# Start-up reordering of the fused two-layer graph kernel: load order and queues, first-pair transposes, weight sums and adjacency preparation moved into the step schedule

A Trainium2 kernel in Tile, reviewed for correctness before it was run.

## The reference

~~~python
import numpy as np
import jax
import jax.numpy as jnp
def _softmax(x, axis=-1):
    return jax.nn.softmax(x, axis=axis)
def _gelu(x):
    return jax.nn.gelu(x, approximate=True)
def _silu(x):
    return jax.nn.silu(x)
def _sigmoid(x):
    return jax.nn.sigmoid(x)
def _layernorm(x, axis=-1, eps=1e-5):
    m = jnp.mean(x, axis=axis, keepdims=True)
    v = jnp.var(x, axis=axis, keepdims=True)
    return (x - m) / jnp.sqrt(v + eps)
def _scatter_add(tgt, idx, src, axis=0):
    return tgt.at[idx].add(src)
def _segment_sum(src, seg, n):
    return jax.ops.segment_sum(src, seg, n)
kernel_name = 'mk_adj_resnorm_d2_adj_512_afa544'
def setup_inputs(seed: int = 0):
    np.random.seed(seed)
    _w = jnp.asarray
    def _rec_inputs():
        import jax
        import jax.numpy as jnp
        _gk = jax.random.key(seed)
        x = -0.0002928 + 1 * jax.random.normal(jax.random.fold_in(_gk, 1), (64, 256, 512), jnp.float32)
        _a = jax.random.bernoulli(jax.random.fold_in(_gk, 2), 0.125, (256, 256))
        _af = _a.astype(jnp.float32)
        adj = _af
        return x, adj
    x, adj = _rec_inputs()
    def _L0_gnn_setup():
        import jax, jax.numpy as jnp
        import numpy as np
        B, N, D, H = (4, 2048, 512, 8)
        HD = D // H
        key = jax.random.key(seed)
        ks = jax.random.split(key, 10)
        x = jax.random.normal(ks[0], (B, N, D), dtype=jnp.float32)
        adj = (jax.random.uniform(ks[1], (N, N)) < 0.1).astype(jnp.float32)
        s = 1.0 / np.sqrt(D)
        Wq = jax.random.normal(ks[2], (D, D), dtype=jnp.float32) * s
        Wk = jax.random.normal(ks[3], (D, D), dtype=jnp.float32) * s
        Wv = jax.random.normal(ks[4], (D, D), dtype=jnp.float32) * s
        Wo = jax.random.normal(ks[5], (D, D), dtype=jnp.float32) * s
        bq = jnp.zeros((D,), jnp.float32)
        bk = jnp.zeros((D,), jnp.float32)
        bv = jnp.zeros((D,), jnp.float32)
        bo = jnp.zeros((D,), jnp.float32)
        return {'x': x, 'adj': adj, 'Wq': Wq, 'bq': bq, 'Wk': Wk, 'bk': bk, 'Wv': Wv, 'bv': bv, 'Wo': Wo, 'bo': bo}
    _L0_gnn_all = _L0_gnn_setup()
    _L0_gnn_in = {k: v for k, v in _L0_gnn_all.items() if k in ('Wq', 'bq', 'Wk', 'bk', 'Wv', 'bv', 'Wo', 'bo', )}
    del _L0_gnn_all
    def _L1_gnn_setup():
        import jax, jax.numpy as jnp
        import numpy as np
        B, N, D, O = (8, 4096, 512, 512)
        key = jax.random.key(seed)
        k1, k2, k3, k4 = jax.random.split(key, 4)
        x = jax.random.normal(k1, (B, N, D), dtype=jnp.float32)
        adj = jax.random.uniform(k2, (N, N), dtype=jnp.float32)
        weight = jax.random.normal(k3, (D, O), dtype=jnp.float32) * 0.02
        bias = jax.random.normal(k4, (O,), dtype=jnp.float32) * 0.02
        return {'x': x, 'adj': adj, 'weight': weight, 'bias': bias}
    _L1_gnn_all = _L1_gnn_setup()
    _L1_gnn_in = {k: v for k, v in _L1_gnn_all.items() if k in ('weight', 'bias', )}
    del _L1_gnn_all
    return {
        "x": x,
        "adj": adj,
        "L0_gnn_Wq": _L0_gnn_in["Wq"],
        "L0_gnn_bq": _L0_gnn_in["bq"],
        "L0_gnn_Wk": _L0_gnn_in["Wk"],
        "L0_gnn_bk": _L0_gnn_in["bk"],
        "L0_gnn_Wv": _L0_gnn_in["Wv"],
        "L0_gnn_bv": _L0_gnn_in["bv"],
        "L0_gnn_Wo": _L0_gnn_in["Wo"],
        "L0_gnn_bo": _L0_gnn_in["bo"],
        "L1_gnn_weight": _L1_gnn_in["weight"],
        "L1_gnn_bias": _L1_gnn_in["bias"],
    }
def reference(x, adj, L0_gnn_Wq, L0_gnn_bq, L0_gnn_Wk, L0_gnn_bk, L0_gnn_Wv, L0_gnn_bv, L0_gnn_Wo, L0_gnn_bo, L1_gnn_weight, L1_gnn_bias):
    import jax
    import jax.numpy as jnp
    def _L0_gnn_ref(x, adj, Wq, bq, Wk, bk, Wv, bv, Wo, bo):
        import jax, jax.numpy as jnp
        import numpy as np
        B, N, D, H = (4, 2048, 512, 8)
        HD = D // H
        b, n, d = x.shape
        q = (x @ Wq + bq).reshape(b, n, H, HD)
        k = (x @ Wk + bk).reshape(b, n, H, HD)
        v = (x @ Wv + bv).reshape(b, n, H, HD)
        scores = jnp.einsum('bqhd,bkhd->bhqk', q, k) / jnp.sqrt(jnp.float32(HD))
        scores = scores + (1.0 - adj)[None, None, :, :] * -1000000000.0
        attn = jax.nn.softmax(scores, axis=-1)
        out = jnp.einsum('bhqk,bkhd->bqhd', attn, v).reshape(b, n, d)
        return out @ Wo + bo
    def _L1_gnn_ref(x, adj, weight, bias):
        import jax, jax.numpy as jnp
        import numpy as np
        B, N, D, O = (8, 4096, 512, 512)
        y = jnp.einsum('nm,bmd->bnd', adj, x)
        out = jnp.einsum('bnd,do->bno', y, weight) + bias
        return out
    x = _layernorm(x + _L0_gnn_ref(x, adj, L0_gnn_Wq, L0_gnn_bq, L0_gnn_Wk, L0_gnn_bk, L0_gnn_Wv, L0_gnn_bv, L0_gnn_Wo, L0_gnn_bo), axis=-1)
    x = _layernorm(x + _L1_gnn_ref(x, adj, L1_gnn_weight, L1_gnn_bias), axis=-1)
    return x
~~~

## The kernel before

This version passed the check below.

~~~python
import math
from contextlib import ExitStack
import concourse.bass as bass
import concourse.tile as tile
from concourse import mybir
from concourse.masks import make_identity
F32 = mybir.dt.float32
AF = mybir.ActivationFunctionType
OP = mybir.AluOpType
AX = mybir.AxisListType
P = 128
H = 8
EPS = 1e-5
MASKED = -1000000000.0
RANGE = 1e15
def tile_adj_resnorm(tc, x, adj, wq, bq, wk, bk, wv, bv, wo, bo, w1, b1, out):
    good = fast(tc, x, adj, wq, bq, wk, bk, wv, bv, wo, bo, w1, b1, out)
    with tc.If(good < P):
        general(tc, x, adj, wq, bq, wk, bk, wv, bv, wo, bo, w1, b1, out)
def fast(tc, x, adj, wq, bq, wk, bk, wv, bv, wo, bo, w1, b1, out):
    nc = tc.nc
    B, N, D = x.shape
    HD = D // H
    DC = D // P
    NC = N // P
    NP = B // 2
    HF = D // 2
    assert B % 2 == 0 and D == 512 and N == 256 and HD == 64
    qscale = 1.0 / math.sqrt(HD)
    xc = x.rearrange("(t b) (c p) d -> t b c p d", b=2, p=P)
    xb = x.rearrange("(t b) (m i) (d q j) -> t d q i (b m) j", b=2, i=32, d=DC, q=4)
    xr = x.rearrange("(t b) (c p) d -> t p b c d", b=2, p=P)
    outr = out.rearrange("(t b) (c p) d -> t b p c d", b=2, p=P)
    ctx = ExitStack()
    pool = lambda name, bufs, **kw: ctx.enter_context(tc.tile_pool(name=name, bufs=bufs, **kw))
    cpool = pool("consts", 1)
    xpool = pool("xp", 1)
    two = pool("two", 2)
    rpool = pool("rp", 2)
    one = pool("one", 1)
    qk = pool("qk", 3)
    four = pool("four", 4)
    small = pool("small", 2)
    ps_at = pool("ps_at", 2, space=bass.MemoryType.PSUM)
    ps_mm = pool("ps_mm", 4, space=bass.MemoryType.PSUM)
    XC, R, XT, Q, K, V, E, SM, O, Y, ST = ({} for _ in range(11))
    def load_x(p, i):
        if p < NP:
            t = XC[p, i] = xpool.tile([P, D], F32, name=f"x{i}")
            if p == 0:
                nc.sync.dma_start(t, xc[p, i // NC, i % NC])
            else:
                for q in range(4):
                    nc.sync.dma_start(t[q * 32:(q + 1) * 32].rearrange("i (m j) -> i m j", j=32), xb[p, i, q])
    def load_r(p):
        if p < NP:
            R[p] = rpool.tile([P, 2, NC, D], F32, name="r")
            nc.sync.dma_start(R[p], xr[p])
    for i in range(4):
        load_x(0, i)
    ident = cpool.tile([P, P], F32, name="ident")
    make_identity(nc, ident)
    def weights(w, name, by_head=False):
        t = cpool.tile([P, 7, 2, HF], F32, name=name)
        b12 = one.tile([P, 2, HF], F32, name="b12")
        for to, k, n in ((b12, 0, 1), (t[:, 0], 0, 0), (t[:, 1], 1, 0), (t[:, 2], 1, 1)):
            quarter = w[k * HF:(k + 1) * HF, n * HF:(n + 1) * HF]
            if by_head:
                for a in range(2):
                    nc.sync.dma_start(to[:, a], quarter.rearrange("(h a i) e -> a h i e", h=4, a=2)[a])
            else:
                nc.sync.dma_start(to, quarter.rearrange("(c p) e -> p c e", p=P))
        return t, b12
    def weight_sums(t, b12):
        b11, b21, b22, t1, t2, t3, t4 = (t[:, i] for i in range(7))
        nc.vector.tensor_tensor(t1, b12, b11, op=OP.subtract)
        nc.vector.tensor_tensor(t2, b22, t1, op=OP.subtract)
        nc.vector.tensor_tensor(t3, b22, b12, op=OP.subtract)
        nc.vector.tensor_tensor(t4, b21, t2, op=OP.subtract)
    def by_partition(b, name):
        t = cpool.tile([P, DC], F32, name=name)
        nc.scalar.dma_start(t, b.rearrange("(c p) -> p c", p=P))
        return t
    def on_all(b, name):
        t = cpool.tile([P, D], F32, name=name)
        nc.scalar.dma_start(t, b.partition_broadcast(P))
        return t
    bq_s, bk_s = by_partition(bq, "bq"), by_partition(bk, "bk")
    bv_s = cpool.tile([P, DC], F32, name="bv")
    for d in range(DC):
        nc.scalar.dma_start(bv_s[:, d:d + 1], bv.rearrange("(g h a i u) -> g a h i u", h=4, a=2, i=32, u=1)[d // 2, d % 2])
    W = {}
    for name, w in (("v", wv), ("q", wq), ("k", wk)):
        W[name], b12 = weights(w, "w" + name)
        weight_sums(W[name], b12)
    adj_s = one.tile([P, NC, N], F32, name="rs")
    nc.scalar.dma_start(adj_s, adj.rearrange("(c p) m -> p c m", p=P))
    bo_s, b1_s = on_all(bo, "bo"), on_all(b1, "b1")
    load_r(0)
    load_r(1)
    ones = cpool.tile([P, 32], F32, name="ones")
    nc.gpsimd.memset(ones, 1.0)
    power = cpool.tile([P, 4], F32, name="power")
    nc.gpsimd.memset(power, -0.5)
    adjT = cpool.tile([P, NC, N], F32, name="adjT")
    pt = ps_mm.tile([P, NC, N], F32, name="mm")
    for mc in range(NC):
        for c in range(NC):
            nc.tensor.transpose(pt[:, mc, c * P:(c + 1) * P], adj_s[:, c, mc * P:(mc + 1) * P], ident)
    nc.vector.tensor_copy(adjT, pt)
    acc = cpool.tile([P, N // 32], F32, name="acc")
    square = one.tile([P, NC, N], F32, name="z")
    nc.vector.tensor_tensor(square, adj_s, adj_s, op=OP.mult)
    nc.vector.tensor_tensor(square, square, adj_s, op=OP.not_equal)
    nc.vector.memset(acc, 0.0)
    nc.vector.tensor_reduce(acc[:, 0:1], square, AX.XY, OP.max)
    nc.vector.tensor_scalar(acc, acc, RANGE * RANGE, None, op0=OP.mult)
    def weights_of_outputs():
        W["1"], b12 = weights(w1, "w1")
        weight_sums(W["1"], b12)
        W["o"], b12 = weights(wo, "wo", True)
        weight_sums(W["o"], b12)
        wide = one.tile([P, DC, P], F32, name="z")
        nc.vector.tensor_copy(wide, bv_s[:, :, None].to_broadcast([P, DC, P]))
        pm = ps_mm.tile([P, 2, HF], F32, name="mm")
        for n, blocks in enumerate(((W["o"][:, 0], W["o"][:, 1]), (b12, W["o"][:, 2]))):
            for d in range(DC):
                nc.tensor.matmul(pm[:, n, :], wide[:, d, :], blocks[d // 2][:, d % 2, :], start=d == 0,
                                 stop=d == DC - 1)
        nc.vector.tensor_tensor(bo_s, bo_s, pm.rearrange("p n e -> p (n e)"), op=OP.add)
    due = []
    def later(n, f, *args):
        due.append([n, f, args])
    def tick():
        for d in due:
            d[0] -= 1
        ready = [d for d in due if d[0] <= 0]
        due[:] = [d for d in due if d[0] > 0]
        for _, f, args in ready:
            f(*args)
    SEVEN = [("a11", 0, 0, True), ("a12", 1, 1, True), ("s2", 4, 0, False), ("s3", 5, 1, True),
             ("s1", 3, 0, False), ("a22", 6, 1, False), ("s4", 2, 0, False)]
    def row_sums(lo, hi, name):
        flat = lambda t: t.rearrange("p k b i -> p k (b i)")
        a11, a21, a12, a22 = flat(lo[:, 0]), flat(lo[:, 1]), flat(hi[:, 0]), flat(hi[:, 1])
        sums = one.tile([P, 3, 2, HF], F32, name=name)
        s1, s2, s4 = (sums[:, i] for i in range(3))
        for i, args in enumerate(((s1, a21, a22, OP.add), (s2, s1, a11, OP.subtract), (a21, a11, a21, OP.subtract),
                                  (s4, a12, s2, OP.subtract))):
            later(i + 1, nc.vector.tensor_tensor, *args)
        return dict(a11=a11, a12=a12, a22=a22, s1=s1, s2=s2, s3=a21, s4=s4)
    BANKS = {}
    def block_product(key, i, rows, w, weight_first):
        name, t, bank, begins = SEVEN[i]
        if begins:
            BANKS[key, bank] = ps_mm.tile([P, 2, HF], F32, name="mm")
        pm = BANKS[key, bank]
        left, right = (w[:, t], rows[name]) if weight_first else (rows[name], w[:, t])
        for j in range(2):
            for k in range(2):
                nc.tensor.matmul(pm[:, j, :], left[:, k, j * P:(j + 1) * P], right[:, k, :],
                                 start=begins and j == 0 and k == 0, stop=k == 1, skip_group_check=True)
        return pm
    def x_t(p, i):
        if i == 0:
            XT[p] = two.tile([P, NC, DC, 2, P], F32, name="xT")
        xs = XC.pop((p, i))
        if p == 0:
            pt = ps_mm.tile([P, DC, P], F32, name="mm")
            for d in range(DC):
                nc.tensor.transpose(pt[:, d, :], xs[:, d * P:(d + 1) * P], ident)
            nc.scalar.activation(XT[p][:, i % NC, :, i // NC, :], pt, AF.Copy)
        else:
            nc.vector.transpose(XT[p][:, :, i].rearrange("p c b i -> p b c i"),
                                xs.rearrange("p (b c i) -> p b c i", b=2, c=NC))
        load_x(p + 1, i)
    def x_sums(p, i):
        XT[p] = row_sums(XT[p][:, :, 0:2], XT[p][:, :, 2:4], "xs")
    def assembled(i, pm, out, first):
        half, chunk = ((0, 0), (0, 0), (0, 1), (1, 1), (1, 1), (0, 1), (1, 0))[i]
        to = out(half, chunk)
        if i in (0, 2, 3, 6):
            first(to, pm, half)
        else:
            nc.vector.tensor_tensor(to, to, pm, op=OP.add)
    def q_or_k(p, i, is_k):
        T, b = (K, bk_s) if is_k else (Q, bq_s)
        pm = block_product("qk"[is_k], i, XT[p], W["qk"[is_k]], True)
        def out(g, c):
            if (p, g) not in T:
                T[p, g] = qk.tile([P, NC, 2, 2, P], F32, name="kT" if is_k else "qT")
            return T[p, g][:, c].rearrange("p a b i -> p a (b i)")
        def first(to, pm, g):
            for a in range(2):
                nc.scalar.activation(to[:, a], pm[:, a], AF.Identity, bias=b[:, 2 * g + a:2 * g + a + 1])
        assembled(i, pm, out, first)
    def v_rows(p, i):
        pm = block_product("v", i, XT[p], W["v"], False)
        def out(g, c):
            if (p, g) not in V:
                V[p, g] = four.tile([P, NC, 2, HF], F32, name="v")
            return V[p, g][:, c]
        assembled(i, pm, out, lambda to, pm, g: nc.scalar.activation(to, pm, AF.Copy))
    def q_cols(p, i):
        q_or_k(p, i, False)
    def k_cols(p, i):
        q_or_k(p, i, True)
    UNITS = [(g, b) for g in range(2) for b in range(2)]
    def scores(p, u):
        g, b = UNITS[u]
        for kc in range(NC):
            sc = ps_at.tile([P, 2, 2, N], F32, name="at")
            for a in range(2):
                for s in range(2):
                    r = slice(s * HD, (s + 1) * HD)
                    nc.tensor.matmul(sc[:, s, a, :], K[p, g][r, kc, a, b, :], Q[p, g][r, :, a, b, :],
                                     start=True, stop=True)
            e = E[p, u, kc] = one.tile([P, 2, 2, N], F32, name=f"e{kc}")
            nc.scalar.activation(e, sc, AF.Exp, scale=qscale)
            later(1 + kc, masked, p, u, kc)
    def masked(p, u, kc):
        e = E[p, u, kc].rearrange("p s a n -> p (s a) n")
        nc.vector.tensor_tensor(e, e, adjT[:, kc:kc + 1, :].to_broadcast([P, 4, N]), op=OP.mult)
        if kc:
            later(1, summed, p, u)
    def summed(p, u):
        sm = SM[p, u] = one.tile([P, 2, 2, N], F32, name="sm")
        nc.vector.tensor_tensor(sm, E[p, u, 0], E[p, u, 1], op=OP.add)
    def values(p, u):
        g, b = UNITS[u]
        if (p, g) not in O:
            O[p, g] = four.tile([P, NC, 2, 2, P], F32, name="o")
        while (p, u) not in SM:
            tick()
        e = [E.pop((p, u, kc)) for kc in range(NC)]
        sm = SM.pop((p, u))
        at = ps_at.tile([P, 2, 2, N], F32, name="at")
        for a in range(2):
            for kc in range(NC):
                for h in range(4):
                    col = h * HD + a * 32
                    nc.tensor.matmul(at[h * 32:(h + 1) * 32, 0, a, :], V[p, g][:, kc, b, col:col + 32],
                                     e[kc][:, h % 2, h // 2, :], start=kc == 0, stop=kc == NC - 1)
        for h in range(4):
            nc.tensor.matmul(at[h * 32:(h + 1) * 32, 1, 0, :], ones, sm[:, h % 2, h // 2, :], start=True, stop=True)
        later(1, divided, p, u, at)
    def divided(p, u, at):
        g, b = UNITS[u]
        z = one.tile([P, N], F32, name="z")
        nc.vector.transpose(z, at[:, 1, 0, :])
        z1 = z.rearrange("p (j k) -> p j k", k=32)[:, :, 0]
        rz = small.tile([P, N // 32], F32, name="rz")
        nc.vector.reciprocal(rz, z1)
        rs = one.tile([P, N], F32, name="rs")
        nc.vector.transpose(rs, rz[:, :, None].to_broadcast([P, N // 32, 32]))
        nc.vector.tensor_tensor(O[p, g][:, :, :, b, :].rearrange("p c a i -> p a c i"),
                                at[:, 0].rearrange("p a (c i) -> p a c i", c=NC),
                                rs.rearrange("p (c i) -> p c i", c=NC)[:, None].to_broadcast([P, 2, NC, P]), op=OP.mult)
        seen = small.tile([P, N // 32], F32, name="seen")
        nc.gpsimd.tensor_tensor(seen, rz, z1, op=OP.add)
        nc.gpsimd.tensor_tensor(acc, acc, seen, op=OP.add)
        if u == 3:
            O[p] = row_sums(O.pop((p, 0)), O.pop((p, 1)), "ys")
    def biased(p, b, bias):
        nc.vector.tensor_tensor(R[p][:, b], R[p][:, b], bias[:, None, :].to_broadcast([P, NC, D]), op=OP.add)
    def with_bo(p, b):
        biased(p, b, bo_s)
    def stats(p, layer, b, c):
        if (p, layer) not in ST:
            ST[p, layer] = small.tile([P, 4, nc.vector.BN_AGGR_DIM], F32, name="mv")
        st = small.tile([P, nc.vector.BN_STATS_DIM], F32, name="st")
        nc.vector.bn_stats(st, R[p][:, b, c, :])
        nc.vector.bn_aggr(ST[p, layer][:, 2 * b + c, :], st)
    def rstd_of(p, layer):
        mv = ST[p, layer]
        ve = small.tile([P, 4], F32, name="ve")
        nc.vector.tensor_scalar(ve, mv[:, :, 1], EPS, None, op0=OP.add)
        rstd = ST[p, layer, "r"] = small.tile([P, 4], F32, name="rstd")
        nc.gpsimd.tensor_tensor(rstd, ve, power, op=OP.pow)
    def normed(p, layer):
        mv, rstd = ST.pop((p, layer)), ST.pop((p, layer, "r"))
        for b in range(2):
            for c in range(NC):
                i = 2 * b + c
                nc.vector.tensor_scalar(R[p][:, b, c, :], R[p][:, b, c, :], mv[:, i, 0:1], rstd[:, i:i + 1],
                                        op0=OP.subtract, op1=OP.mult)
            if layer:
                nc.sync.dma_start(outr[p, b], R[p][:, b])
        if layer:
            R.pop(p)
            load_r(p + 2)
    def onto_r(p, layer, i, rows, w):
        pm = block_product("r", i, rows, w, False)
        out = lambda half, c: R[p][:, :, c, half * HF:(half + 1) * HF]
        assembled(i, pm, out, lambda to, pm, half: nc.vector.tensor_tensor(to, to, pm, op=OP.add))
        if i >= 5:
            for b in range(2):
                stats(p, layer, b, 6 - i)
        if i == 6:
            rstd_of(p, layer)
            later(1, normed, p, layer)
    def o_proj(p, i):
        while p not in O:
            tick()
        onto_r(p, 0, i, O[p], W["o"])
    def adj_x(p, i):
        b, half = divmod(i, 2)
        if b == 0:
            Y[p, half] = four.tile([P, NC, 2, 2, P], F32, name="o")
        pm = ps_mm.tile([P, 2, N], F32, name="mm")
        for j in range(2):
            d = half * 2 + j
            for mc in range(NC):
                nc.tensor.matmul(pm[:, j, :], R[p][:, b, mc, d * P:(d + 1) * P], adjT[:, mc, :],
                                 start=mc == 0, stop=mc == NC - 1)
        nc.scalar.activation(Y[p, half][:, :, :, b, :].rearrange("p c j i -> p j c i"), pm.rearrange("p j (c i) -> p j c i", c=NC), AF.Copy)
        if half:
            later(1, biased, p, b, b1_s)
        if i == 3:
            Y[p] = row_sums(Y.pop((p, 0)), Y.pop((p, 1)), "ys")
    def last(p, i):
        onto_r(p, 1, i, Y[p], W["1"])
    def between(w):
        pre = [w + 1] if w + 1 < NP else []
        post = [w - 1] if w >= 1 else []
        a = lambda f, n, t: [(t, f, p, i) for p in pre for i in range(n)]
        z = lambda f, n, t: [(t, f, p, i) for p in post for i in range(n)]
        both = lambda m, n: [s for pair in zip(m, n) for s in pair] if m and n else m + n
        o, v, q, k = z(o_proj, 7, 1.72), a(v_rows, 7, 1.72), a(q_cols, 7, 1.72), a(k_cols, 7, 1.72)
        bo_steps = [(0.0, with_bo, w, b) for b in range(2) if 0 <= w < NP]
        x_steps = [(0.0, x_t, w + 2, i) for i in range(4) if w + 2 < NP]
        wk = both(z(last, 7, 1.72), k)
        return a(x_sums, 1, 0.0) + both(o, v) + q[:3] + z(adj_x, 4, 1.72) + q[3:5] + bo_steps + q[5:] + \
            wk[:2] + x_steps[:2] + wk[2:4] + x_steps[2:] + wk[4:]
    for i in range(4):
        x_t(0, i)
    for w in range(-1, NP + 1):
        steps = between(w)
        slots = [(f, w, u) for u in range(4) for f in (scores, values)] if 0 <= w < NP else []
        whole, done, n = sum(s[0] for s in steps), 0.0, len(slots)
        while steps or slots:
            if slots and done >= whole * (n - len(slots)) / n - 1e-6:
                f, p, u = slots.pop(0)
                f(p, u)
            elif steps:
                t, f, p, i = steps.pop(0)
                f(p, i)
                done += t
                tick()
            else:
                f, p, u = slots.pop(0)
                f(p, u)
                tick()
        if w == -1:
            weights_of_outputs()
    while due:
        tick()
    good = one.tile([P, N // 32], F32, name="good")
    nc.vector.tensor_scalar(good, acc, RANGE, None, op0=OP.is_le)
    least = one.tile([P, 1], F32, name="least")
    nc.vector.tensor_reduce(least, good, AX.X, OP.min)
    count = ps_mm.tile([P, 1], F32, name="mm")
    nc.tensor.matmul(count[0:32], ones, least, start=True, stop=True)
    n_good = one.tile([1, 1], mybir.dt.int32, name="n_good")
    nc.vector.tensor_copy(n_good, count[0:1])
    got = nc.values_load(n_good[0:1, 0:1], min_val=0, max_val=P,
                         skip_runtime_bounds_check_because="it counts partitions")
    ctx.close()
    return got
def general(tc, x, adj, wq, bq, wk, bk, wv, bv, wo, bo, w1, b1, out):
    nc = tc.nc
    B, N, D = x.shape
    DC, NC, G, HG = D // P, N // P, 2, H // 2
    xr = x.rearrange("b (c p) d -> b p c d", p=P)
    outr = out.rearrange("b (c p) d -> b p c d", p=P)
    with ExitStack() as ctx:
        cpool = ctx.enter_context(tc.tile_pool(name="g_consts", bufs=1))
        work = ctx.enter_context(tc.tile_pool(name="g_work", bufs=1))
        small = ctx.enter_context(tc.tile_pool(name="g_small", bufs=2))
        ps_sc = ctx.enter_context(tc.tile_pool(name="g_sc", bufs=1, space=bass.MemoryType.PSUM))
        ps_mm = ctx.enter_context(tc.tile_pool(name="g_mm", bufs=2, space=bass.MemoryType.PSUM))
        ident = cpool.tile([P, P], F32, name="g_ident")
        make_identity(nc, ident)
        def weights(w, name):
            t = cpool.tile([P, DC, D], F32, name=name)
            nc.sync.dma_start(t, w.rearrange("(c p) e -> p c e", p=P))
            return t
        def on_all(b, name):
            t = cpool.tile([P, D], F32, name=name)
            nc.sync.dma_start(t, b.partition_broadcast(P))
            return t
        def by_partition(b, name):
            t = cpool.tile([P, DC], F32, name=name)
            nc.sync.dma_start(t, b.rearrange("(c p) -> p c", p=P))
            return t
        wq_s, wk_s, wv_s = weights(wq, "g_wq"), weights(wk, "g_wk"), weights(wv, "g_wv")
        wo_s, w1_s = weights(wo, "g_wo"), weights(w1, "g_w1")
        bq_s, bk_s = by_partition(bq, "g_bq"), by_partition(bk, "g_bk")
        bv_s, bo_s, b1_s = on_all(bv, "g_bv"), on_all(bo, "g_bo"), on_all(b1, "g_b1")
        adj_s = cpool.tile([P, NC, N], F32, name="g_adj")
        nc.sync.dma_start(adj_s, adj.rearrange("(c p) m -> p c m", p=P))
        mask = cpool.tile([P, NC, N], F32, name="g_mask")
        nc.vector.tensor_scalar(mask, adj_s, -1.0, 1.0, op0=OP.mult, op1=OP.add)
        nc.vector.tensor_scalar(mask, mask, MASKED, None, op0=OP.mult)
        adjT = cpool.tile([P, NC, N], F32, name="g_adjT")
        pt = ps_mm.tile([P, NC, N], F32, name="g_mm")
        for mc in range(NC):
            for c in range(NC):
                nc.tensor.transpose(pt[:, mc, c * P:(c + 1) * P], adj_s[:, c, mc * P:(mc + 1) * P], ident)
        nc.vector.tensor_copy(adjT, pt)
        power = cpool.tile([P, 1], F32, name="g_power")
        nc.gpsimd.memset(power, -0.5)
        def flipped(to, rows, c):
            pt = ps_mm.tile([P, DC, P], F32, name="g_mm")
            for d in range(DC):
                nc.tensor.transpose(pt[:, d, :], rows[:, c, d * P:(d + 1) * P], ident)
            nc.vector.tensor_copy(to[:, :, c * P:(c + 1) * P], pt)
        def product(left, right, n):
            pm = ps_mm.tile([P, n], F32, name="g_mm")
            for d in range(DC):
                nc.tensor.matmul(pm, left(d), right(d), start=d == 0, stop=d == DC - 1)
            return pm
        def layer_norm(y, res, pm):
            nc.vector.tensor_tensor(y, pm, res, op=OP.add)
            st = small.tile([P, nc.vector.BN_STATS_DIM], F32, name="g_st")
            nc.vector.bn_stats(st, y)
            mv = small.tile([P, nc.vector.BN_AGGR_DIM], F32, name="g_mv")
            nc.vector.bn_aggr(mv, st)
            ve = small.tile([P, 1], F32, name="g_ve")
            nc.vector.tensor_scalar(ve, mv[:, 1:2], EPS, None, op0=OP.add)
            rstd = small.tile([P, 1], F32, name="g_rstd")
            nc.gpsimd.tensor_tensor(rstd, ve, power, op=OP.pow)
            nc.vector.tensor_scalar(y, y, mv[:, 0:1], rstd, op0=OP.subtract, op1=OP.mult)
        with tc.For_i(0, B, 1) as i:
            X = work.tile([P, NC, D], F32, name="g_x")
            nc.sync.dma_start(X, xr[bass.ds(i, 1)].rearrange("o p c d -> p (o c) d"))
            XT = work.tile([P, DC, N], F32, name="g_xT")
            for c in range(NC):
                flipped(XT, X, c)
            QT = work.tile([P, DC, N], F32, name="g_qT")
            KT = work.tile([P, DC, N], F32, name="g_kT")
            for w, b, to in ((wq_s, bq_s, QT), (wk_s, bk_s, KT)):
                for c in range(DC):
                    pm = product(lambda d: w[:, d, c * P:(c + 1) * P], lambda d: XT[:, d, :], N)
                    nc.vector.tensor_scalar(to[:, c, :], pm, b[:, c:c + 1], None, op0=OP.add)
            nc.vector.tensor_scalar(QT, QT, 1.0 / math.sqrt(D // H), None, op0=OP.mult)
            V = work.tile([P, NC, D], F32, name="g_v")
            for c in range(NC):
                pm = product(lambda d: XT[:, d, c * P:(c + 1) * P], lambda d: wv_s[:, d, :], D)
                nc.vector.tensor_tensor(V[:, c, :], pm, bv_s, op=OP.add)
                nc.vector.tensor_tensor(X[:, c, :], X[:, c, :], bo_s, op=OP.add)
            O = work.tile([P, NC, D], F32, name="g_o")
            for c in range(NC):
                for g in range(G):
                    sc = ps_sc.tile([P, 2, HG // 2, N], F32, name="g_sc")
                    for a in range(HG // 2):
                        for s in range(2):
                            r = slice(s * 64, (s + 1) * 64)
                            nc.tensor.matmul(sc[:, s, a, :], QT[r, g * 2 + a, c * P:(c + 1) * P],
                                             KT[r, g * 2 + a, :], start=True, stop=True)
                    e = work.tile([P, HG, N], F32, name="g_e")
                    nc.vector.tensor_tensor(e, sc.rearrange("p s a n -> p (s a) n"),
                                            mask[:, c:c + 1, :].to_broadcast([P, HG, N]), op=OP.add)
                    top = small.tile([P, HG], F32, name="g_top")
                    nc.vector.tensor_reduce(top, e, AX.X, OP.max, negate=True)
                    total = small.tile([P, HG], F32, name="g_total")
                    for j in range(HG):
                        nc.scalar.activation(e[:, j, :], e[:, j, :], AF.Exp, bias=top[:, j:j + 1],
                                             accum_out=total[:, j:j + 1])
                    rs = small.tile([P, HG], F32, name="g_rs")
                    nc.vector.reciprocal(rs, total)
                    eT = work.tile([P, NC, HG, P], F32, name="g_eT")
                    for kc in range(NC):
                        pt = ps_mm.tile([P, HG, P], F32, name="g_mm")
                        for j in range(HG):
                            nc.tensor.transpose(pt[:, j, :], e[:, j, kc * P:(kc + 1) * P], ident)
                        nc.vector.tensor_copy(eT[:, kc], pt)
                    pv = ps_mm.tile([P, HG, 64], F32, name="g_mm")
                    for j in range(HG):
                        h = g * HG + 2 * (j % 2) + j // 2
                        for kc in range(NC):
                            nc.tensor.matmul(pv[:, j, :], eT[:, kc, j, :], V[:, kc, h * 64:(h + 1) * 64],
                                             start=kc == 0, stop=kc == NC - 1)
                    for j in range(HG):
                        h = g * HG + 2 * (j % 2) + j // 2
                        nc.vector.tensor_scalar(O[:, c, h * 64:(h + 1) * 64], pv[:, j, :], rs[:, j:j + 1], None,
                                                op0=OP.mult)
            for c in range(NC):
                flipped(XT, O, c)
            for c in range(NC):
                pm = product(lambda d: XT[:, d, c * P:(c + 1) * P], lambda d: wo_s[:, d, :], D)
                layer_norm(X[:, c, :], X[:, c, :], pm)
            for d in range(DC):
                pm = ps_mm.tile([P, N], F32, name="g_mm")
                for mc in range(NC):
                    nc.tensor.matmul(pm, X[:, mc, d * P:(d + 1) * P], adjT[:, mc, :], start=mc == 0,
                                     stop=mc == NC - 1)
                nc.vector.tensor_copy(QT[:, d, :], pm)
            for c in range(NC):
                nc.vector.tensor_tensor(X[:, c, :], X[:, c, :], b1_s, op=OP.add)
                pm = product(lambda d: QT[:, d, c * P:(c + 1) * P], lambda d: w1_s[:, d, :], D)
                layer_norm(V[:, c, :], X[:, c, :], pm)
            nc.sync.dma_start(outr[bass.ds(i, 1)].rearrange("o p c d -> p (o c) d"), V)
_INS = ['x', 'adj', 'L0_gnn_Wq', 'L0_gnn_bq', 'L0_gnn_Wk', 'L0_gnn_bk', 'L0_gnn_Wv', 'L0_gnn_bv',
        'L0_gnn_Wo', 'L0_gnn_bo', 'L1_gnn_weight', 'L1_gnn_bias']
_OUTS = [((64, 256, 512), 'float32')]
def kernel(**inputs):
    import numpy as _np
    import concourse.bacc as _bacc
    import concourse.tile as _tile
    from concourse import mybir as _mybir
    from concourse.bass_utils import run_bass_kernel_spmd as _run
    nc = _bacc.Bacc("TRN2", target_bir_lowering=False, num_devices=1)
    arrays, args = {}, []
    for name in _INS:
        a = _np.ascontiguousarray(inputs[name])
        arrays[f"in_{name}_dram"] = a
        args.append(nc.dram_tensor(f"in_{name}_dram", a.shape, _mybir.dt.from_np(a.dtype), kind="ExternalInput").ap())
    for i, (shape, dtype) in enumerate(_OUTS):
        dt = _mybir.dt.from_np(_np.dtype(dtype))
        args.append(nc.dram_tensor(f"out_{i}_dram", shape, dt, kind="ExternalOutput").ap())
    with _tile.TileContext(nc) as tc:
        tile_adj_resnorm(tc, *args)
    r = _run(nc, [arrays], core_ids=[0])
    got = tuple(r.results[0][f"out_{i}_dram"] for i in range(len(_OUTS)))
    return got[0]
~~~

## The change

The change shortens the start of the kernel. The first pair of batches is loaded and transposed chunk by chunk, so that the first two block products of V can begin as soon as chunk 0 of both batches is ready. Weight sums, the adjacency transpose and the setup of the output weights become steps placed ahead of their first use. The temporary `b12` quarters and `adj_s` borrow slots (`e0`, `e1`, `sm`) that are idle until attention starts, and the wv load moves to the scalar queue.

~~~diff
--- before.py
+++ after.py
@@ -47,9 +47,9 @@
     def load_x(p, i):
         if p < NP:
             t = XC[p, i] = xpool.tile([P, D], F32, name=f"x{i}")
             if p == 0:
-                nc.sync.dma_start(t, xc[p, i // NC, i % NC])
+                nc.sync.dma_start(t, xc[p, i % 2, i // 2])
             else:
                 for q in range(4):
                     nc.sync.dma_start(t[q * 32:(q + 1) * 32].rearrange("i (m j) -> i m j", j=32), xb[p, i, q])
     def load_r(p):
@@ -59,72 +59,70 @@
     for i in range(4):
         load_x(0, i)
     ident = cpool.tile([P, P], F32, name="ident")
     make_identity(nc, ident)
-    def weights(w, name, by_head=False):
-        t = cpool.tile([P, 7, 2, HF], F32, name=name)
-        b12 = one.tile([P, 2, HF], F32, name="b12")
-        for to, k, n in ((b12, 0, 1), (t[:, 0], 0, 0), (t[:, 1], 1, 0), (t[:, 2], 1, 1)):
+    W, B12 = {}, {}
+    def weights(name, w, b12, queue, by_head=False):
+        t = W[name] = cpool.tile([P, 7, 2, HF], F32, name="w" + name)
+        b12 = B12[name] = one.tile([P, 2, HF], F32, name=b12)
+        for to, k, n in ((t[:, 0], 0, 0), (t[:, 1], 1, 0), (b12, 0, 1), (t[:, 2], 1, 1)):
             quarter = w[k * HF:(k + 1) * HF, n * HF:(n + 1) * HF]
             if by_head:
                 for a in range(2):
-                    nc.sync.dma_start(to[:, a], quarter.rearrange("(h a i) e -> a h i e", h=4, a=2)[a])
+                    queue.dma_start(to[:, a], quarter.rearrange("(h a i) e -> a h i e", h=4, a=2)[a])
             else:
-                nc.sync.dma_start(to, quarter.rearrange("(c p) e -> p c e", p=P))
-        return t, b12
-    def weight_sums(t, b12):
+                queue.dma_start(to, quarter.rearrange("(c p) e -> p c e", p=P))
+    def weight_sums(name, _):
+        t, b12 = W[name], B12[name]
         b11, b21, b22, t1, t2, t3, t4 = (t[:, i] for i in range(7))
         nc.vector.tensor_tensor(t1, b12, b11, op=OP.subtract)
         nc.vector.tensor_tensor(t2, b22, t1, op=OP.subtract)
         nc.vector.tensor_tensor(t3, b22, b12, op=OP.subtract)
         nc.vector.tensor_tensor(t4, b21, t2, op=OP.subtract)
     def by_partition(b, name):
         t = cpool.tile([P, DC], F32, name=name)
-        nc.scalar.dma_start(t, b.rearrange("(c p) -> p c", p=P))
+        nc.sync.dma_start(t, b.rearrange("(c p) -> p c", p=P))
         return t
     def on_all(b, name):
         t = cpool.tile([P, D], F32, name=name)
-        nc.scalar.dma_start(t, b.partition_broadcast(P))
+        nc.sync.dma_start(t, b.partition_broadcast(P))
         return t
+    weights("v", wv, "b12", nc.scalar)
+    weights("q", wq, "e0", nc.sync)
     bq_s, bk_s = by_partition(bq, "bq"), by_partition(bk, "bk")
+    weights("k", wk, "e1", nc.sync)
+    adj_s = one.tile([P, NC, N], F32, name="sm")
+    nc.sync.dma_start(adj_s, adj.rearrange("(c p) m -> p c m", p=P))
+    load_r(0)
+    load_r(1)
     bv_s = cpool.tile([P, DC], F32, name="bv")
     for d in range(DC):
-        nc.scalar.dma_start(bv_s[:, d:d + 1], bv.rearrange("(g h a i u) -> g a h i u", h=4, a=2, i=32, u=1)[d // 2, d % 2])
-    W = {}
-    for name, w in (("v", wv), ("q", wq), ("k", wk)):
-        W[name], b12 = weights(w, "w" + name)
-        weight_sums(W[name], b12)
-    adj_s = one.tile([P, NC, N], F32, name="rs")
-    nc.scalar.dma_start(adj_s, adj.rearrange("(c p) m -> p c m", p=P))
+        nc.sync.dma_start(bv_s[:, d:d + 1], bv.rearrange("(g h a i u) -> g a h i u", h=4, a=2, i=32, u=1)[d // 2, d % 2])
     bo_s, b1_s = on_all(bo, "bo"), on_all(b1, "b1")
-    load_r(0)
-    load_r(1)
     ones = cpool.tile([P, 32], F32, name="ones")
     nc.gpsimd.memset(ones, 1.0)
     power = cpool.tile([P, 4], F32, name="power")
     nc.gpsimd.memset(power, -0.5)
     adjT = cpool.tile([P, NC, N], F32, name="adjT")
-    pt = ps_mm.tile([P, NC, N], F32, name="mm")
-    for mc in range(NC):
-        for c in range(NC):
-            nc.tensor.transpose(pt[:, mc, c * P:(c + 1) * P], adj_s[:, c, mc * P:(mc + 1) * P], ident)
-    nc.vector.tensor_copy(adjT, pt)
     acc = cpool.tile([P, N // 32], F32, name="acc")
-    square = one.tile([P, NC, N], F32, name="z")
-    nc.vector.tensor_tensor(square, adj_s, adj_s, op=OP.mult)
-    nc.vector.tensor_tensor(square, square, adj_s, op=OP.not_equal)
-    nc.vector.memset(acc, 0.0)
-    nc.vector.tensor_reduce(acc[:, 0:1], square, AX.XY, OP.max)
-    nc.vector.tensor_scalar(acc, acc, RANGE * RANGE, None, op0=OP.mult)
-    def weights_of_outputs():
-        W["1"], b12 = weights(w1, "w1")
-        weight_sums(W["1"], b12)
-        W["o"], b12 = weights(wo, "wo", True)
-        weight_sums(W["o"], b12)
+    def adj_t(*_):
+        pt = ps_mm.tile([P, NC, N], F32, name="mm")
+        for mc in range(NC):
+            for c in range(NC):
+                nc.tensor.transpose(pt[:, mc, c * P:(c + 1) * P], adj_s[:, c, mc * P:(mc + 1) * P], ident)
+        nc.vector.tensor_copy(adjT, pt)
+        square = one.tile([P, NC, N], F32, name="z")
+        nc.vector.tensor_tensor(square, adj_s, adj_s, op=OP.mult)
+        nc.vector.tensor_tensor(square, square, adj_s, op=OP.not_equal)
+        nc.vector.memset(acc, 0.0)
+        nc.vector.tensor_reduce(acc[:, 0:1], square, AX.XY, OP.max)
+        nc.vector.tensor_scalar(acc, acc, RANGE * RANGE, None, op0=OP.mult)
+    def bv_wo(*_):
         wide = one.tile([P, DC, P], F32, name="z")
         nc.vector.tensor_copy(wide, bv_s[:, :, None].to_broadcast([P, DC, P]))
         pm = ps_mm.tile([P, 2, HF], F32, name="mm")
-        for n, blocks in enumerate(((W["o"][:, 0], W["o"][:, 1]), (b12, W["o"][:, 2]))):
+        t, b12 = W["o"], B12["o"]
+        for n, blocks in enumerate(((t[:, 0], t[:, 1]), (b12, t[:, 2]))):
             for d in range(DC):
                 nc.tensor.matmul(pm[:, n, :], wide[:, d, :], blocks[d // 2][:, d % 2, :], start=d == 0,
                                  stop=d == DC - 1)
         nc.vector.tensor_tensor(bo_s, bo_s, pm.rearrange("p n e -> p (n e)"), op=OP.add)
@@ -139,10 +137,10 @@
         for _, f, args in ready:
             f(*args)
     SEVEN = [("a11", 0, 0, True), ("a12", 1, 1, True), ("s2", 4, 0, False), ("s3", 5, 1, True),
              ("s1", 3, 0, False), ("a22", 6, 1, False), ("s4", 2, 0, False)]
+    flat = lambda t: t.rearrange("p k b i -> p k (b i)")
     def row_sums(lo, hi, name):
-        flat = lambda t: t.rearrange("p k b i -> p k (b i)")
         a11, a21, a12, a22 = flat(lo[:, 0]), flat(lo[:, 1]), flat(hi[:, 0]), flat(hi[:, 1])
         sums = one.tile([P, 3, 2, HF], F32, name=name)
         s1, s2, s4 = (sums[:, i] for i in range(3))
         for i, args in enumerate(((s1, a21, a22, OP.add), (s2, s1, a11, OP.subtract), (a21, a11, a21, OP.subtract),
@@ -162,21 +160,24 @@
                                  start=begins and j == 0 and k == 0, stop=k == 1, skip_group_check=True)
         return pm
     def x_t(p, i):
         if i == 0:
-            XT[p] = two.tile([P, NC, DC, 2, P], F32, name="xT")
+            t = two.tile([P, NC, DC, 2, P], F32, name="xT")
+            XT[p] = dict(t=t, a11=flat(t[:, 0, 0:2]), a12=flat(t[:, 0, 2:4]))
+        t = XT[p]["t"]
         xs = XC.pop((p, i))
         if p == 0:
             pt = ps_mm.tile([P, DC, P], F32, name="mm")
             for d in range(DC):
                 nc.tensor.transpose(pt[:, d, :], xs[:, d * P:(d + 1) * P], ident)
-            nc.scalar.activation(XT[p][:, i % NC, :, i // NC, :], pt, AF.Copy)
+            nc.scalar.activation(t[:, i // 2, :, i % 2, :], pt, AF.Copy)
         else:
-            nc.vector.transpose(XT[p][:, :, i].rearrange("p c b i -> p b c i"),
+            nc.vector.transpose(t[:, :, i].rearrange("p c b i -> p b c i"),
                                 xs.rearrange("p (b c i) -> p b c i", b=2, c=NC))
         load_x(p + 1, i)
     def x_sums(p, i):
-        XT[p] = row_sums(XT[p][:, :, 0:2], XT[p][:, :, 2:4], "xs")
+        t = XT[p]["t"]
+        XT[p] = row_sums(t[:, :, 0:2], t[:, :, 2:4], "xs")
     def assembled(i, pm, out, first):
         half, chunk = ((0, 0), (0, 0), (0, 1), (1, 1), (1, 1), (0, 1), (1, 0))[i]
         to = out(half, chunk)
         if i in (0, 2, 3, 6):
@@ -329,12 +330,20 @@
         o, v, q, k = z(o_proj, 7, 1.72), a(v_rows, 7, 1.72), a(q_cols, 7, 1.72), a(k_cols, 7, 1.72)
         bo_steps = [(0.0, with_bo, w, b) for b in range(2) if 0 <= w < NP]
         x_steps = [(0.0, x_t, w + 2, i) for i in range(4) if w + 2 < NP]
         wk = both(z(last, 7, 1.72), k)
+        if w == -1:
+            return [(0.45, x_t, 0, 0), (0.45, x_t, 0, 1)] + v[:2] + [(0.45, x_t, 0, 2), (0.45, x_t, 0, 3)] + \
+                [(0.0, weight_sums, "v", 0), (0.0, x_sums, 0, 0)] + v[2:6] + [(0.0, weight_sums, "q", 0)] + v[6:] + \
+                q[:3] + [(0.0, weight_sums, "k", 0)] + q[3:] + [(0.45, adj_t, 0, 0)] + k[:2] + x_steps[:2] + k[2:4] + \
+                x_steps[2:] + k[4:]
+        if w == 0:
+            weights("1", w1, "b12", nc.sync)
+            v[4:4] = [(0.0, weight_sums, "1", 0)]
+            q[:0] = [(0.0, lambda *_: weights("o", wo, "b12", nc.sync, True), 0, 0)]
+            q[4:4] = [(0.86, bv_wo, 0, 0), (0.0, weight_sums, "o", 0)]
         return a(x_sums, 1, 0.0) + both(o, v) + q[:3] + z(adj_x, 4, 1.72) + q[3:5] + bo_steps + q[5:] + \
             wk[:2] + x_steps[:2] + wk[2:4] + x_steps[2:] + wk[4:]
-    for i in range(4):
-        x_t(0, i)
     for w in range(-1, NP + 1):
         steps = between(w)
         slots = [(f, w, u) for u in range(4) for f in (scores, values)] if 0 <= w < NP else []
         whole, done, n = sum(s[0] for s in steps), 0.0, len(slots)
@@ -350,10 +359,8 @@
             else:
                 f, p, u = slots.pop(0)
                 f(p, u)
                 tick()
-        if w == -1:
-            weights_of_outputs()
     while due:
         tick()
     good = one.tile([P, N // 32], F32, name="good")
     nc.vector.tensor_scalar(good, acc, RANGE, None, op0=OP.is_le)
~~~

## The check

The check is the build for the chip, then a run in the instruction-level simulator with its race detector on. The run must end, and the outputs must be finite and agree with the reference within bounds. The ways it can end:

A. it passes
B. a data race: two accesses to the same memory (SBUF, PSUM or DRAM) that nothing orders, a PSUM bank conflict among them
C. a semaphore race: a wait that different increments can meet, or an increment or clear that is not ordered with a wait and can change what the wait sees
D. deadlock or hang: instructions wait on each other for ever, whether the build finds the cycle, the simulator stops, or the run times out
E. NaN or inf turns up in an output or on the way
F. wrong values: finite, but they differ from the reference by more than the check allows
G. a read of memory that was never written or still holds another tile's data, or an access out of bounds
H. the build refuses the kernel: no space, an operand or instruction that the hardware rules do not allow, or a check of the builder such as low-precision accumulation
I. the chip stops the program with an error

## The review, before the run

**Least trusted: the order of `x_sums` and `v[2:6]` when w = -1.** `row_sums` does not issue its four operations. It queues them with `later(i + 1, nc.vector.tensor_tensor, *args)`: s1 after one tick, s2 after two, s3 (in place over a21) after three, s4 after four. The driver calls `tick()` once after each step.

The old list was `x_sums, v0, v1, v2, ...`. The ticks after x_sums, v0 and v1 issued s1, s2 and s3. So v2 (`"s2"`) and v3 (`"s3"`) found their operands written.

The new list is `... v0, v1, x_t, x_t, weight_sums, x_sums, v2, v3, v4, v5, ...`. Counted out:
- x_sums runs, and its tick issues s1 only.
- `v_rows(0, 2)` runs `("s2", 4, 0, False)` and reads `sums[:, 1]`, which nothing has written. The tick after it issues s2.
- `v_rows(0, 3)` reads `"s3"`, which still holds plain a21. The tick after it issues `a21 = a11 - a21`.
- v4 reads s1, already written. Its tick issues s4, in time for v6.

Tile derives order from the order in which code is issued. The late write of s2 therefore becomes a write after the matmul's read, and no dependency makes v2 wait for it. `v_rows` has no guard like `while p not in O: tick()`.

This is the first tile of tag `xs`, whose slot belongs to no earlier tile, so the simulator holds NaN there. The PE multiplies NaN into bank 0 of V, which already holds a11·b11. `first` copies it into `V[0, 0]` chunk 1, and i = 4 and i = 6 carry the same bank on. Only half 0, chunk 0 of V stays clean.

Attention sums over all keys, so the NaN reaches O, R and the output of batches 0 and 1. `acc` watches only the adjacency, `rz` and `z1`, so V's NaN does not send the kernel to `general`. Even without the NaN, v3's wrong s3 would give wrong values.

**Checked and safe:**
- x layout: `xc[p, i % 2, i // 2]` and `t[:, i // 2, :, i % 2, :]` agree. After x_t 0 and 1, chunk 0 of both batches is present, which is all that a11 and a12 (v0, v1) need. Their early views match those in `row_sums`.
- Weight sums: v0 and v1 use only t = 0 and 1, loaded by DMA. `weight_sums` v precedes v2, which needs t = 4. Those of q and k precede q0 and k0 in the list.
- Tag `b12`: the tile of v is last read in w = -1. That of `"1"` is loaded in `between(0)` and last read at `v[4:4]`, before `"o"` is loaded at the head of q.
- Tags `e0`, `e1`, `sm`: last start-up reads are `weight_sums` q, `weight_sums` k and `adj_t`, all before the first scores in w = 0. The 2 KiB tiles fit the 4 KiB slots.
- Tag `z`: `square` and `wide` are each finished within their own step. No slot cycle found.
- `bo_s`: after the inserts, `q[3:5]` is q2 and `bv_wo`, ahead of `bo_steps`. `with_bo` reads the corrected bias.
- `ps_mm`: bank A of V stays open across two x transposes, with the a12 bank briefly live. Four slots suffice. `bv_wo` and `adj_t` take their own banks.
- `adjT` and `acc` are written in w = -1, before the first `masked` and `divided`.
- Step signatures: `weight_sums(name, _)`, `adj_t(*_)`, `bv_wo(*_)` and the lambda accept the two arguments.

The remaining doubt is the form of the report. The root is a read of unwritten SBUF, but such bytes are filled with NaN rather than refused, so the visible failure should be the NaN.

A 2%, B 2%, C 1%, D 3%, E 54%, F 5%, G 30%, H 2%, I 1%.

Forecast: E.

## The result

The version read memory that it had not written, or went out of bounds.

~~~text
RuntimeError: Attempt to read data for sbuf tensor xs_203 (id: 35) accessed memory that's uninitialized
~~~

## The repair

A later version passed the same check. Against the failing version:

~~~diff
--- before.py
+++ after.py
@@ -333,7 +333,7 @@
         wk = both(z(last, 7, 1.72), k)
         if w == -1:
             return [(0.45, x_t, 0, 0), (0.45, x_t, 0, 1)] + v[:2] + [(0.45, x_t, 0, 2), (0.45, x_t, 0, 3)] + \
-                [(0.0, weight_sums, "v", 0), (0.0, x_sums, 0, 0)] + v[2:6] + [(0.0, weight_sums, "q", 0)] + v[6:] + \
+                [(0.0, x_sums, 0, 0), (0.0, weight_sums, "v", 0)] + v[2:6] + [(0.0, weight_sums, "q", 0)] + v[6:] + \
                 q[:3] + [(0.0, weight_sums, "k", 0)] + q[3:] + [(0.45, adj_t, 0, 0)] + k[:2] + x_steps[:2] + k[2:4] + \
                 x_steps[2:] + k[4:]
         if w == 0:
~~~

## Why

**The fault.** At w = -1 too few ticks pass between `x_sums` and the block products that read its results.

`row_sums` allocates the `xs` tile but issues none of its four operations. `later(i + 1, nc.vector.tensor_tensor, *args)` queues them with counts 1 to 4. The driver calls `tick()` once after each step, and at w = -1 `slots` is empty, so every step takes that branch.

Before the change `x_sums` came first, followed by v0, v1 and v2. The ticks after x_sums, v0 and v1 issued s1, s2 and s3, so v2 found s2 written with one tick to spare.

The change moved v0 and v1 ahead of `x_sums` and placed `(0.0, weight_sums, "v", 0), (0.0, x_sums, 0, 0)` directly before `v[2:6]`. The order becomes:

1. `weight_sums` runs. Its tick finds no row sum queued yet, so it helps none.
2. `x_sums` runs. Its tick issues s1, which writes `sums[:, 0]`.
3. v2 runs `("s2", 4, 0, False)`, and its matmuls take `sums[:, 1]` as the stationary operand. Nothing has written it. The tick afterwards issues s2.
4. v3 reads `"s3"`, which is still plain a21. The tick afterwards issues the in-place subtraction.
5. v4 reads s1, already written. Its predecessor's ticks have not issued s4; the tick after v4 does, in time for v6.

Tile takes dependencies from issue order. To it, the write of s2 follows the matmul's read, so nothing makes the matmul wait for that write. This is the first `xs` tile of its single slot, so no earlier tile of this kernel has written there. The tool reports uninitialized memory in `xs_203`. That message names the tile but not the instruction; the v2 matmul is identified by the count above.

**The repair.** One line swaps the two steps to `(0.0, x_sums, 0, 0), (0.0, weight_sums, "v", 0)`. The tick after `x_sums` issues s1, the tick after `weight_sums` issues s2, and then v2 reads it. The tick after v2 issues s3, and then v3 reads it. The tick after v3 issues s4, ahead of v6.

`weight_sums` still precedes v2, the first product that needs a computed weight block (t = 4). The swap cures both the unwritten s2 and the stale s3, and it does not merely quiet the checker: the repaired version also passed the comparison with the reference. No other line differs.

The slack for s2 and s3 is now zero. With no step left between `x_sums` and v2, the fault would come back. A guard in `v_rows` like the `while p not in O: tick()` of `o_proj` would be sturdier (not run); it would need a test that the sum itself has been issued, because `x_sums` sets `XT[p]` at once.

The run stopped at the read, so it does not show the effect of the stale s3 on its own.

## On a chip

Yes, by the code: the matmul would take whatever bytes lie in `sums[:, 1]`, and v3 would use a21 in place of a11 - a21, so V of the first pair would be wrong in every part but half 0, chunk 0, and the outputs of batches 0 and 1 with it. No chip run is shown, and whether the stale bytes would be finite or NaN is not settled by anything shown.

## The review in hindsight

The review found the cause and chose the wrong letter. The step that decided the cause was counting ticks against the queue: "x_sums runs, and its tick issues s1 only", followed by `v_rows(0, 2)` reading `sums[:, 1]`, "which nothing has written". The run names the same tile, and the repair changes exactly that order.

The flaw is in the paragraph on the form of the report: "such bytes are filled with NaN rather than refused, so the visible failure should be the NaN." That treated the fill as the only consequence and assumed the simulator would let the read through. The tool stopped at the read itself. The review's own order of events pointed there, because the matmul's read of the unwritten block comes before any NaN could reach PSUM, V or an output. The list of endings gives a read of memory that was never written its own letter, so G should have outweighed E.

## What to carry to other kernels

When work is deferred by a step or tick counter, moving a consumer or the producer in the list can change how many ticks lie between them. Recount, for each deferred write, the tick that issues it against the step that reads it. A scheduler that takes order from the issued code cannot make a read wait for a write issued after it. In this run the read of unwritten memory was reported at the read, before any NaN downstream.
